# Filler matmuls on the tensor engine, into PSUM bank 3, at the end of each round's edge phase and the start of its node phase

A Trainium2 kernel in raw Bass, reviewed for correctness before it was run.

## The reference

~~~python
import numpy as np
import jax
import jax.numpy as jnp
def _softmax(x, axis=-1):
    return jax.nn.softmax(x, axis=axis)
def _gelu(x):
    return jax.nn.gelu(x, approximate=True)
def _silu(x):
    return jax.nn.silu(x)
def _sigmoid(x):
    return jax.nn.sigmoid(x)
def _layernorm(x, axis=-1, eps=1e-05):
    m = jnp.mean(x, axis=axis, keepdims=True)
    v = jnp.var(x, axis=axis, keepdims=True)
    return (x - m) / jnp.sqrt(v + eps)
def _scatter_add(tgt, idx, src, axis=0):
    return tgt.at[idx].add(src)
def _segment_sum(src, seg, n):
    return jax.ops.segment_sum(src, seg, n)
kernel_name = 'mk_gnn_preln_d2_gnn_r8_b67702'
def setup_inputs(seed: int=0):
    np.random.seed(seed)
    _w = jnp.asarray
    def _rec_inputs():
        import jax
        import jax.numpy as jnp
        _gk = jax.random.key(seed)
        x = -0.0001006 + 1 * jax.random.normal(jax.random.fold_in(_gk, 1), (12500, 96), jnp.float32)
        src = jax.random.randint(jax.random.fold_in(_gk, 2), (200000,), 0, 12500, jnp.int32)
        dst = jax.random.randint(jax.random.fold_in(_gk, 3), (200000,), 0, 12500, jnp.int32)
        _o = jnp.argsort(dst, stable=True)
        src = src[_o]
        dst = dst[_o]
        edge_attr_32 = 0.000196303 + 1.00016 * jax.random.normal(jax.random.fold_in(_gk, 12), (200000, 32), jnp.float32)
        return (x, src, dst, edge_attr_32)
    x, src, dst, edge_attr_32 = _rec_inputs()
    def _L0_gnn_setup():
        import jax, jax.numpy as jnp
        import numpy as np
        N_NODES = 6250
        N_EDGES = 100000
        D_FEAT = 96
        L = 0.5
        key = jax.random.key(seed)
        k1, k2, k3 = jax.random.split(key, 3)
        h = jax.random.normal(k1, (N_NODES, D_FEAT), dtype=jnp.float32)
        src = jax.random.randint(k2, (N_EDGES,), 0, N_NODES, dtype=jnp.int64)
        dst = jax.random.randint(k3, (N_EDGES,), 0, N_NODES, dtype=jnp.int64)
        return {'h': h, 'src': src, 'dst': dst}
    _L0_gnn_all = _L0_gnn_setup()
    _L0_gnn_in = {k: v for k, v in _L0_gnn_all.items() if k in ()}
    del _L0_gnn_all
    def _L1_gnn_setup():
        import jax, jax.numpy as jnp
        import numpy as np
        N, E = (6250, 100000)
        DIN = DOUT = 96
        DE = 32
        def _egnn_conv(x, src, dst, edge_attr, W_msg, W_edge, W_root, b):
            msg = x[src] @ W_msg + edge_attr @ W_edge
            agg = jax.ops.segment_max(msg, dst, num_segments=x.shape[0])
            agg = jnp.where(jnp.isneginf(agg), 0.0, agg)
            return agg + x @ W_root + b
        key = jax.random.key(seed)
        ks = jax.random.split(key, 10)
        rn = lambda k, sh, sc: jax.random.normal(k, sh, jnp.float32) * sc
        return {'X': rn(ks[0], (N, DIN), 1.0), 'edge_index': jax.random.randint(ks[1], (2, E), 0, N, jnp.int32), 'edge_attr': rn(ks[2], (E, DE), 1.0), 'W1_msg': rn(ks[3], (DIN, DOUT), DIN ** (-0.5)), 'W1_edge': rn(ks[4], (DE, DOUT), DE ** (-0.5)), 'W1_root': rn(ks[5], (DIN, DOUT), DIN ** (-0.5)), 'b1': jnp.zeros((DOUT,), jnp.float32), 'W2_msg': rn(ks[6], (DOUT, DOUT), DOUT ** (-0.5)), 'W2_edge': rn(ks[7], (DE, DOUT), DE ** (-0.5)), 'W2_root': rn(ks[8], (DOUT, DOUT), DOUT ** (-0.5)), 'b2': jnp.zeros((DOUT,), jnp.float32)}
    _L1_gnn_all = _L1_gnn_setup()
    _L1_gnn_in = {k: v for k, v in _L1_gnn_all.items() if k in ('W1_msg', 'W1_edge', 'W1_root', 'b1', 'W2_msg', 'W2_edge', 'W2_root', 'b2')}
    del _L1_gnn_all
    return {'x': x, 'src': src, 'dst': dst, 'edge_attr_32': edge_attr_32, 'L1_gnn_W1_msg': _L1_gnn_in['W1_msg'], 'L1_gnn_W1_edge': _L1_gnn_in['W1_edge'], 'L1_gnn_W1_root': _L1_gnn_in['W1_root'], 'L1_gnn_b1': _L1_gnn_in['b1'], 'L1_gnn_W2_msg': _L1_gnn_in['W2_msg'], 'L1_gnn_W2_edge': _L1_gnn_in['W2_edge'], 'L1_gnn_W2_root': _L1_gnn_in['W2_root'], 'L1_gnn_b2': _L1_gnn_in['b2']}
def reference(x, src, dst, edge_attr_32, L1_gnn_W1_msg, L1_gnn_W1_edge, L1_gnn_W1_root, L1_gnn_b1, L1_gnn_W2_msg, L1_gnn_W2_edge, L1_gnn_W2_root, L1_gnn_b2):
    import jax
    import jax.numpy as jnp
    def _L0_gnn_ref(h, src, dst):
        import jax, jax.numpy as jnp
        import numpy as np
        N_NODES = 6250
        N_EDGES = 100000
        D_FEAT = 96
        L = 0.5
        N = h.shape[0]
        deg = jax.ops.segment_sum(jnp.ones_like(dst, dtype=h.dtype), dst, num_segments=N)
        inv_deg = (1.0 / jnp.maximum(deg, 1.0))[:, None]
        def mean_agg(x):
            msg_sum = jax.ops.segment_sum(x[src], dst, num_segments=N)
            return msg_sum * inv_deg
        neigh1 = mean_agg(h)
        neigh2 = mean_agg(neigh1)
        return L * neigh1 + (1.0 - L) * neigh2
    def _L1_gnn_ref(X, edge_index, edge_attr, W1_msg, W1_edge, W1_root, b1, W2_msg, W2_edge, W2_root, b2):
        import jax, jax.numpy as jnp
        import numpy as np
        N, E = (6250, 100000)
        DIN = DOUT = 96
        DE = 32
        def _egnn_conv(x, src, dst, edge_attr, W_msg, W_edge, W_root, b):
            msg = x[src] @ W_msg + edge_attr @ W_edge
            agg = jax.ops.segment_max(msg, dst, num_segments=x.shape[0])
            agg = jnp.where(jnp.isneginf(agg), 0.0, agg)
            return agg + x @ W_root + b
        src, dst = (edge_index[0], edge_index[1])
        c1 = jax.nn.leaky_relu(_egnn_conv(X, src, dst, edge_attr, W1_msg, W1_edge, W1_root, b1))
        c2 = jax.nn.leaky_relu(_egnn_conv(c1, src, dst, edge_attr, W2_msg, W2_edge, W2_root, b2))
        return c2
    edge_index = jnp.stack([src, dst])
    h = jnp.maximum(_layernorm(x, axis=-1), 0.0)
    x = x + _L0_gnn_ref(h, src, dst)
    h = jnp.maximum(_layernorm(x, axis=-1), 0.0)
    x = x + _L1_gnn_ref(h, edge_index, edge_attr_32, L1_gnn_W1_msg, L1_gnn_W1_edge, L1_gnn_W1_root, L1_gnn_b1, L1_gnn_W2_msg, L1_gnn_W2_edge, L1_gnn_W2_root, L1_gnn_b2)
    return x
_drawn_inputs = setup_inputs
def setup_inputs(seed=0):
    import zlib
    import numpy as np
    out = dict(_drawn_inputs(seed))
    spreads = {'L1_gnn_b1': (0.0, 0.308), 'L1_gnn_b2': (0.0, 0.31)}
    factors = {}
    for name, (base, spread) in spreads.items():
        noise = np.random.default_rng([zlib.crc32(name.encode()), seed]).standard_normal(out[name].shape)
        drawn = base * np.exp(spread * noise) if base else spread * noise
        out[name] = jnp.asarray(drawn.astype(out[name].dtype))
    for name, factor in factors.items():
        out[name] = (out[name] * factor).astype(out[name].dtype)
    return out
~~~

## The kernel before

This version passed the check below.

Parts that the change does not touch are left out, as marked.

~~~python
from contextlib import ExitStack
import numpy as np
import concourse.bass as bass
from concourse import mybir
F32 = mybir.dt.float32
BF16 = mybir.dt.bfloat16
I32 = mybir.dt.int32
U32 = mybir.dt.uint32
U8 = mybir.dt.uint8
ALU = mybir.AluOpType
ACT = mybir.ActivationFunctionType
AXIS = mybir.AxisListType
P = 128
N, D = 12500, 96
E, DE = 200000, 32
GRP = 4
GROUPS = -(-E // (P * GRP))
COLS = GROUPS * GRP
SLOTS = P * COLS
RING = 8
UNIT = 2
UNITS = 3
HOTS = 3
SCANS = 3
BLOCK = 32
HALF = BLOCK // 2
PAIR = 16
SIDES = {r: {0: list(range(50, 390, 48)), 1: list(range(44, 390, 48))} for r in (0, 1)}
SIDES |= {r: {0: [55, 110, 164, 219, 274, 330, 383], 1: [70, 146, 223, 298, 374]} for r in (2, 3)}
SWEEPS = -(-GROUPS // RING)
LAST = GROUPS - (SWEEPS - 1) * RING
W = GRP * P
WHOLE = E // P
REST = E - P * WHOLE
ASIDE = {r: {g: (e, b) for e in SIDES[r] for b, g in enumerate(SIDES[r][e])} for r in SIDES}
LISTS = {(0, 0): 32, (1, 0): 32, (0, 1): 64, (1, 1): 64, (2, 0): 96, (3, 0): 96, (2, 1): 112, (3, 1): 112}
ENDING = 32 + len(SIDES[0][0])
TILES = -(-N // P)
LEFT = N - (TILES - 1) * P
CHUNK = 7
CHUNKS = TILES // CHUNK
NPAD = P * TILES
X = D + 2
WIDE = NPAD + P
BIG = float(np.finfo(np.float32).max)
EPS = 1e-5
SLOPE = 0.01
ROUNDS = 4
ARENA = 10464
BANK = 512
PREP_START = 3
PREP_ALL = 21
PREP_MAX = 24
assert CHUNK * CHUNKS == TILES and CHUNKS % 2 == 0 and LAST == RING - 1 and GROUPS % UNIT == 1
assert GRP * (GROUPS - 1) < WHOLE and REST > 0
assert all(2 <= g % RING and RING <= g < GROUPS - 1 for r in ASIDE for g in ASIDE[r])
assert all(len(ASIDE[r]) == sum(map(len, SIDES[r].values())) for r in ASIDE) and ENDING < 64 and len(SIDES[2][0]) <= 16
assert 6 * COLS <= TILES * D and N < NPAD and 2 * SWEEPS == TILES
def known(q):
    return isinstance(q, int)
def after(q, n):
    return q >= n if known(q) else True
def pipeline(engine, body, lag):
    first = 2 + lag + (2 + lag) % 2
    pairs = (CHUNKS - first - 1) // 2
    for k in range(first):
        body(k, k % 2)
    with engine.Fori(0, pairs) as i:
        for s in range(2):
            body(i * 2 + (first + s), s)
    for k in range(first + 2 * pairs, CHUNKS + lag):
        body(k, k % 2)
def has(k, lag):
    return 0 <= k - lag < CHUNKS if known(k) else True
def gnn(nc, x, srcs, order, cur, prev, nxt, cur_r, prev_r, eat, wm1, we1, wr1, b1, wm2, we2, wr2, b2, out):
    with ExitStack() as ctx:
        def sb(name, shape, dt=F32):
            return ctx.enter_context(nc.sbuf_tensor(name, shape, dt))
        def sem(name):
            return ctx.enter_context(nc.semaphore(name))
        def sems(name, of, slots=0):
            one = (lambda n: [sem(f"{n}_slot{s}") for s in range(slots)]) if slots else sem
            return {k: one(f"{name}_{k}") for k in of}
        flags = nc.dram_tensor("flags", (SLOTS,), F32).ap()
        tables = [nc.dram_tensor(f"table{r}", (NPAD, D), F32).ap() for r in range(ROUNDS)]
# ... lines 86 to 105 left out
        def carve(at, shape, dt=F32, parts=P):
            n = int(np.prod(shape[1:]))
            w = n if dt == F32 else n // 2
            v = arena[0:parts, at:at + w]
            v = v if dt == F32 else v.bitcast(dt)
            names = "abcd"[:len(shape) - 1]
            if len(names) > 1:
                v = v.rearrange(f"p ({' '.join(names)}) -> p {' '.join(names)}",
                                **{c: m for c, m in zip(names, shape[1:])})
# ... lines 115 to 125 left out
        spread_c, at = carve(at, [P, 2, CHUNK, P])
        hbuf, at = carve(at, [P, 2, CHUNK, D])
        nout, at = carve(at, [P, 2, CHUNK, D])
        tmp, at = carve(at, [P, CHUNK, D])
        win_f, at = carve(at, [X, 2, CHUNK, P], parts=X)
        assert at <= ARENA
        h_turned_sb = sb("h_turned_sb", [D + 1, P])
        scale = sb("scale", [P, TILES])
        rel_c = sb("rel_c", [P, 2, CHUNK])
        node_rel = sb("node_rel", [P, TILES])
        tile_at = sb("tile_at", [P, TILES])
        stats = sb("stats", [P, 2, CHUNK, 6])
        mv = sb("mv", [P, 2, CHUNK, 2])
        std = sb("std", [P, 2, CHUNK])
        rstd = sb("rstd", [P, 2, CHUNK])
        nbias = sb("nbias", [P, 2, CHUNK])
        eps = sb("eps", [P, 1])
        ident = sb("ident", [P, P])
        ident_b = sb("ident_b", [P, P], BF16)
        upto_b = sb("upto_b", [P, P], BF16)
        ones_b = sb("ones_b", [P, 1], BF16)
        iota_1 = sb("iota_1", [P, P])
        iota_b = sb("iota_b", [P, P], BF16)
        wroot = sb("wroot", [D + 1, 2, D])
        wme = sb("wme", [P, 2, D])
        ps = ctx.enter_context(nc.psum_tensor("ps", [P, 8 * BANK], F32))
        WIN, ROWS, RUNT, COUNT = 0, 2 * BANK, 6 * BANK, 2 * BANK
        IDS = 4 * BANK
        ids = ps[:, IDS:IDS + P]
        SPREAD, TURNED = (4 * BANK, 6 * BANK), (0, 2 * BANK)
        EDGE_ROWS, OWN = 5 * BANK, GRP * D
        PE_LAG = {0: 2, 1: 1, 2: 2, 3: 2}
        LAGS = {0: 1, 1: 2, 2: 1, 3: 1}
        POOL_HOTS = {0: 3, 1: 7, 2: 4, 3: 4}
        rounds, sums, maxima = range(ROUNDS), (0, 1), (2, 3)
        s_dst, s_next, s_src, s_w = sem("dst_in"), sem("next_dst_in"), sem("src_in"), sem("weights_in")
        s_row, flag_row, s_flags = sem("dst_rows_in"), sem("flag_row_steps"), sem("flags_stored")
        s_x = sems("x_in", range(CHUNKS // 2))
        const, xpad = sem("constants_made"), sem("x_padding_made")
        pool_go, dve_go = sem("pool_goes_on"), sem("dve_goes_on")
        prep, cleared = sem("prep_steps"), sem("comp_cleared")
        ranked = sem("ranks_in_psum")
        tail_in = sem("tail_rows_landed")
        side_in = {(r, e): [sem(f"side_rows_landed_{r}_{e}_batch{k}") for k in range(GRP)] for r in (0, 1, 2) for e in SIDES[r]}
        side_in |= {(3, e): side_in[2, e] for e in SIDES[3]}
        s_lists = sem("side_lists_in")
        landed = [sem(f"rows_landed_slot{k}") for k in range(RING)]
        fe_in = sems("flags_and_edge_features_in", maxima, UNITS)
        turned, turned_sb = sems("edge_rows_transposed", maxima), sems("edge_rows_in_feed", maxima)
        ids_ready, ids_placed = sem("node_ids_in_rows"), sem("column_numbers_in_psum")
        hot_ready, picked = sems("onehots_ready", rounds), sems("window_ready", rounds)
        folded = sems("window_in_comp", rounds)
        tile_ready, counted = sem("tile_onehots_ready"), sem("segments_counted")
        count_steps = sem("count_steps")
        rows_ps, scanned = sems("rows_in_psum", maxima), sems("scanned", maxima)
        runT_ps, runT_sb = sems("running_transposed", maxima), sems("running_in_sbuf", maxima)
        wins = sems("windows_copied", rounds)
        win_ps, win_sb = sems("windows_transposed", rounds), sems("windows_in_sbuf", rounds)
        spread_1h, spread_ps = sems("spread_onehots_of_pool", rounds), sems("nodes_in_psum", rounds)
        spread_1h_dve = sems("spread_onehots_of_dve", [r for r in rounds if POOL_HOTS[r] < CHUNK])
        rel_ready, stepA = sems("node_rel_ready", rounds), sems("node_steps", rounds)
        stats_done, aggr_done, std_done = (sems(n, (0, 1)) for n in ("stats_done", "aggr_done", "std_done"))
        rstd_done, nbias_done, normed = (sems(n, (0, 1)) for n in ("rstd_done", "nbias_done", "normed"))
        h_staged, h_ps, h_sb = sem("h_tiles_staged"), sem("h_tiles_transposed"), sem("h_transposes_in_sbuf")
        act_go = sem("act_goes_on")
        root_ps, root_sb = sem("root_tiles_in_psum"), sem("root_tiles_in_sbuf")
        tstored = sems("table_stored", rounds, 2)
        out_stored = sem("output_stored")
        STEPS = {0: 4, 1: 2, 2: 2, 3: 3}
        READ = {0: 3, 1: 1, 2: 1, 3: 1}
        def table_view(t, q):
            return t[bass.ds(q * (CHUNK * P), CHUNK * P), :].rearrange("(t p) d -> p t d", p=P)
        def chunk(buffer, q):
            return buffer[:, bass.ds(q * (CHUNK * D), CHUNK * D)].rearrange("p (t d) -> p t d", t=CHUNK)
        def came(r, slot):
            return 16 * sum(min(WHOLE - g * GRP, GRP) for k in range(r) for g in range(slot, GROUPS, RING) if g not in ASIDE[k])
        def sweeps(r, body):
            for i in range(SWEEPS):
                seen = {seat: sum(g // RING < i and g % RING == seat for g in ASIDE[r]) for seat in range(RING)}
                body(i, RING if i < SWEEPS - 1 else LAST, seen, {g % RING: ASIDE[r][g] for g in ASIDE[r] if g // RING == i})
        def side_rows(engine, r, e, b, q, n):
            k, p0 = q // P, q % P
            at = LISTS[r, e] + b
            for p, byte in enumerate(numbers(engine.engine, low[at:at + 1, q:q + n], (N - 1) * (4 * D)), p0):
                engine.dma_start(side[p:p + 1, e, k, 0:D].bitcast(U8), row_of(r, byte)).then_inc(side_in[r, e][k], 16)
        def tail_rows(engine, r):
            first = GRP * (GROUPS - 1)
            for p0 in range(0, REST, BLOCK):
                at = (WHOLE - first) * P + p0
                for p, byte in enumerate(numbers(engine.engine, low[ENDING:ENDING + 1, at:at + BLOCK], (N - 1) * (4 * D)), p0):
                    engine.dma_start(tail[p:p + 1, 0, 0:D].bitcast(U8), row_of(r, byte)).then_inc(tail_in, 16)
        def row_of(r, byte):
            return table_bytes[r][bass.ds(byte, 4 * D)].rearrange("(a n) -> a n", a=1)
        def side_sums(engine, r, e):
            for s in range(2):
                engine.wait_ge(tstored[r][s], 16 * (CHUNKS // 2))
# ... lines 222 to 235 left out
        def _(sp):
# ... lines 237 to 245 left out
            for q in range(CHUNKS):
                sp.wait_ge(normed[0], q + 1)
                sp.dma_start(table_view(tables[0], q), hbuf[:, q % 2]).then_inc(tstored[0][q % 2], 16)
                if q % 2 == 0 and 3 + q // 2 < CHUNKS // 2:
                    load_x(3 + q // 2)
                elif q == 1:
# ... lines 252 to 255 left out
            for r, e in ((0, 0), (0, 1), (2, 0), (2, 1)):
                for b, g in enumerate(SIDES[r][e]):
                    at = LISTS[r, e] + b
                    sp.dma_start(low[at:at + 1, 0:W], order[g:g + 1, :]).then_inc(s_lists, 16)
            sp.dma_start(low[ENDING:ENDING + 1, 0:W], order[GROUPS - 1:GROUPS, :]).then_inc(s_lists, 16)
            def store_table(r):
                with sp.Fori(0, CHUNKS // 2) as i:
                    for s in range(2):
# ... lines 264 to 266 left out
                        elif r == 1:
                            sp.wait_ge(normed[1], k + 1)
                        else:
                            sp.wait_ge(stepA[2], k * STEPS[2] + STEPS[2])
                        sp.dma_start(table_view(tables[r + 1], k), nout[:, s] if r == 0 else chunk(root, k)).then_inc(tstored[r + 1][s], 16)
            def load_units(r):
                def unit(t):
                    u, n = t % UNITS, min(UNIT, GROUPS - t * UNIT)
                    if t >= UNITS:
                        sp.wait_ge(scanned[r], (t - UNITS + 1) * UNIT)
# ... lines 277 to 283 left out
                for b, g in enumerate(SIDES[r][0]):
                    first = (SIDES[r][0][b - 1] + 1) // UNIT + 2 if b else UNITS - 1
                    while t < first:
                        unit(t)
                        t += 1
                    if b:
                        sp.wait_ge(turned[r], SIDES[r][0][b - 1] + 1)
                    share = (g - 2) // UNIT - first
                    for t in range(first, first + share):
                        unit(t)
                        for h in range((t - first) * (W // HALF) // share, (t - first + 1) * (W // HALF) // share):
                            side_rows(sp, r, 0, b, h * HALF, HALF)
                    t += 1
                    if b == 0:
                        tail_rows(sp, r)
                for t in range(t, -(-GROUPS // UNIT)):
                    unit(t)
            side_sums(sp, 0, 0)
# ... lines 302 to 322 left out
        def _(pool):
            pool.memset(ident[:], 0.0).then_inc(const, 1)
            pool.memset(ident_b[:], 0.0).then_inc(const, 1)
            pool.memset(upto_b[:], 1.0).then_inc(const, 1)
            pool.memset(ones_b[:], 1.0).then_inc(const, 1)
            pool.wait_ge(const, 4)
            for eye in (ident, ident_b):
                pool.affine_select(out=eye[:], in_=eye[:], compare_op=ALU.not_equal, fill=1.0, base=0,
                                   pattern=[[-1, P]], channel_multiplier=1).then_inc(const, 1)
# ... lines 332 to 334 left out
            pool.affine_select(out=upto_b[:], in_=upto_b[:], compare_op=ALU.is_gt, fill=0.0, base=0,
                               pattern=[[0, P]], channel_multiplier=1).then_inc(const, 1)
            for to, w, step, first in ((iota_1, P, 1, 1), (iota_b, P, 1, 0), (tile_at, TILES, P, 0)):
                pool.iota(to[:], pattern=[[step, w]], base=first, channel_multiplier=0,
                          allow_small_or_imprecise_dtypes=True).then_inc(const, 1)
            pool.memset(comp[:], 0.0).then_inc(cleared, 1)
            pool.wait_ge(s_src, 16)
# ... lines 342 to 373 left out
        def _(act):
# ... lines 375 to 399 left out
            for r in range(ROUNDS):
                def copy_rows(g):
                    act.wait_ge(turned[r], g + 1)
                    at = g % UNIT * W
                    act.copy(feed[0:D, g // UNIT % UNITS, at:at + W], ps[0:D, EDGE_ROWS:EDGE_ROWS + W]).then_inc(turned_sb[r], 1)
                def copy_running(g):
                    act.wait_ge(runT_ps[r], g + 1)
                    if g >= SCANS:
                        act.wait_ge(picked[r], g - (SCANS - 1))
                    act.copy(runT[:, g % SCANS].rearrange("p k d -> p (k d)"),
                             ps[:, RUNT + g % 2 * BANK:RUNT + g % 2 * BANK + GRP * D]).then_inc(runT_sb[r], 1)
                def own_part(i, j):
                    past = (r - 2) * TILES + i * 2
                    def root_tile(t):
                        return root[:, (t % TILES) * D:(t % TILES + 1) * D]
                    def own(g):
                        return RUNT + g % 2 * BANK + OWN
                    def stage(t):
                        if t:
                            act.wait_ge(h_ps, t)
                        act.copy(h_tile[:], root_tile(t)).then_inc(h_staged, 1)
                    def turn(t, g):
                        act.wait_ge(h_ps, t + 1)
                        if t:
                            act.wait_ge(root_ps, t)
                        act.copy(h_turned_sb[0:D, :], ps[0:D, own(g):own(g) + P]).then_inc(h_sb, 1)
                    def take(t, g):
                        act.wait_ge(root_ps, t + 1)
                        act.copy(root_tile(t), ps[:, own(g):own(g) + D]).then_inc(root_sb, 1)
                    if j == 0:
                        stage(past)
# ... lines 431 to 439 left out
                def edge_maxima():
                    ahead = None
                    copy_rows(0)
                    for g in range(GROUPS):
                        own_part(g // RING, g % RING)
                        if g + 1 < GROUPS:
                            copy_rows(g + 1)
                        copy_running(g)
                        ahead = fetch_pair(g, ahead)
                    own_part(SWEEPS - 1, RING - 1)
                def fetch_pair(g, ahead):
                    b = sum(at <= g for at in SIDES[r][1])
                    if b == len(SIDES[r][1]):
                        return None
                    first = (SIDES[r][1][b - 1] + 1) // 2 * 2 if b else 2
                    at = (g - first) // 2 * PAIR
                    if g < first or at >= W:
                        return None
                    assert first + 2 * (W // PAIR) <= SIDES[r][1][b]
                    if g == first and b:
                        act.wait_ge(turned[r], SIDES[r][1][b - 1] + 1)
                    of = LISTS[r, 1] + b
# ... lines 462 to 467 left out
                if r:
                    act.wait_ge(win_sb[r - 1], CHUNKS)
                    act.wait_ge(stepA[r - 1], CHUNKS * STEPS[r - 1])
                else:
                    act.wait_ge(const, 11)
                    act.wait_ge(prep, PREP_ALL)
                act.copy(ids, iota_b[:, :]).then_inc(ids_placed, 1)
                if r in sums:
                    side_sums(act, r, 1)
                else:
                    edge_maxima()
                if r == 0:
# ... lines 480 to 484 left out
                def windows_of(k, s, starts):
                    w = X if r == 0 else D
                    if after(k, 2):
                        act.wait_ge(win_ps[r], k - 1)
# ... lines 489 to 496 left out
                def nodes(k, s):
                    if known(k) and k == 0:
                        if r:
                            stage_rel(0, 0)
                        first = starts_of(0)
                        act.wait_ge(folded[r], COLS)
                        windows_of(0, 0, first)
                        windows_of(1, 1, starts_of(1))
                    if not known(k) or k + 2 < CHUNKS:
                        coming = starts_of(k + 2)
                    if r != 1 and has(k, 0):
                        act.wait_ge(win_ps[r], k + 1)
                        if after(k, 2):
                            act.wait_ge(spread_ps[r], k - 1)
                        w = X if r == 0 else D
                        act.copy(win_c[:, s, :, 0:w], ps[:, TURNED[s]:TURNED[s] + CHUNK * P].rearrange("p (t c) -> p t c", c=P)[:, :, 0:w]
                                 ).then_inc(win_sb[r], 1)
                    if r == 1 and has(k, 2):
                        deviation(1, k - 2, s)
                    if r and (not known(k) or k + 1 < CHUNKS):
                        stage_rel(k + 1, 1 - s)
                    if not known(k) or k + 2 < CHUNKS:
                        windows_of(k + 2, s, coming)
                    if r == 1 and has(k, 2):
                        norm(1, k - 2, s)
                pipeline(act, nodes, LAGS[r])
        @block.tensor
        def _(pe):
            pe.wait_ge(const, 11)
            pe.wait_ge(prep, PREP_START)
            for a in range(0, COLS, BANK):
                b = min(a + BANK, COLS)
                pe.matmul(ps[:, a:b], upto_b[:, :], start_b[:, a:b], start=True, stop=True)
            for a in range(0, COLS, BANK):
                b = min(a + BANK, COLS)
                m = pe.matmul(ps[0:1, 4 * BANK + a:4 * BANK + b], ones_b[:, :], start_b[:, a:b], start=True, stop=True)
            m.then_inc(ranked, 1)
            for r in range(ROUNDS):
                def gathered(g, i, j, seen, here):
                    if j in here:
                        e, b = here[j]
                        for k in range(GRP):
                            pe.wait_ge(side_in[r, e][k], (b + 1 + (len(SIDES[2][e]) if r == 3 else 0)) * (P * 16))
                        return [side[:, e, k] for k in range(GRP)]
                    got = [rows[:, j, k] for k in range(GRP)]
                    held = GRP
                    if g == GROUPS - 1:
                        pe.wait_ge(tail_in, (r + 1) * (16 * REST))
                        held = WHOLE - g * GRP
                        got[held:] = [tail[:, k] for k in range(GRP - held)]
                    pe.wait_ge(landed[j], (i - seen[j]) * (16 * GRP) + (16 * held + came(r, j)))
                    return got
                def sum_windows(i, n, seen, here):
                    w = X if r == 0 else D
                    for j in range(n):
                        g = i * RING + j
                        pe.wait_ge(hot_ready[r], g + 1)
                        if r == 0:
                            pe.wait_ge(ids_ready, g + 1)
                        got = gathered(g, i, j, seen, here)
                        if after(g, 2):
                            pe.wait_ge(folded[r], g * GRP - GRP)
                        at = WIN + j % 2 * BANK
                        for k in range(GRP):
                            m = pe.matmul(ps[0:w, at + k * P:at + (k + 1) * P], got[k][:, 0:w], hot[:, g % HOTS, k, :],
                                          start=True, stop=True)
                        m.then_inc(picked[r], 1)
                        if r == 0:
                            pe.wait_ge(tile_ready, g + 1)
                            last = known(g) and g == GROUPS - 1
                            pe.matmul(ps[0:1, COUNT:COUNT + GRP * TILES], ones_b[:, :],
                                      tile_hot[:, g % HOTS].rearrange("p k t -> p (k t)"),
                                      start=(known(g) and g == 0), stop=last, skip_group_check=True).then_inc(counted, 1)
                def turn_rows(g, i, j, seen, here):
                    got = gathered(g, i, j, seen, here)
                    if g:
                        pe.wait_ge(turned_sb[r], g)
                    for k in range(GRP):
                        at = EDGE_ROWS + k * P
                        m = pe.transpose(ps[0:D, at:at + P], got[k][:, 0:D], ident[:, :])
                    m.then_inc(turned[r], 1)
                def product(g):
                    u, q = g // UNIT % UNITS, g % UNIT
                    if q == 0:
                        pe.wait_ge(fe_in[r][u], (g // (UNIT * UNITS) + 1) * 32)
                    pe.wait_ge(turned_sb[r], g + 1)
                    if g >= 2:
                        pe.wait_ge(scanned[r], g - 1)
                    at = ROWS + g % 2 * BANK
                    pe.matmul(ps[0:D, at:at + W], wme[:, r - 2, :], feed[:, u, q * W:(q + 1) * W],
                              start=True, stop=True).then_inc(rows_ps[r], 1)
                def back(g):
                    pe.wait_ge(scanned[r], g + 1)
                    if g >= 2:
                        pe.wait_ge(runT_sb[r], g - 1)
                    own_part(g)
                    for k in range(GRP):
                        at = RUNT + g % 2 * BANK + k * D
                        m = pe.transpose(ps[:, at:at + D], run[:, g % SCANS, k * P:(k + 1) * P], ident[0:D, 0:D])
                    m.then_inc(runT_ps[r], 1)
                def pick(g):
# ... lines 598 to 601 left out
                    for k in range(GRP):
                        at = WIN + g % 2 * BANK + k * P
                        m = pe.matmul(ps[0:D, at:at + P], runT[:, g % SCANS, k, :], hot[:, g % HOTS, k, :],
                                      start=True, stop=True)
                    m.then_inc(picked[r], 1)
                def own_part(g):
                    past = (r - 2) * TILES + g // RING * 2
                    at = RUNT + g % 2 * BANK + OWN
                    def turn(t):
                        pe.wait_ge(h_staged, t + 1)
                        pe.transpose(ps[0:D, at:at + P], h_tile[:, :], ident[:, :]).then_inc(h_ps, 1)
                    def multiply(t):
                        pe.wait_ge(h_sb, t + 1)
                        pe.matmul(ps[:, at:at + D], h_turned_sb[:, :], wroot[:, r - 2, :],
                                  start=True, stop=True).then_inc(root_ps, 1)
                    if g % RING == 0 and past:
                        pe.wait_ge(root_sb, past)
                    if g % RING == 1:
# ... lines 620 to 622 left out
                    if g % RING == 4:
                        turn(past + 1)
                    if g % RING == 5:
                        pe.wait_ge(root_sb, past + 1)
                    if g % RING == 6:
                        multiply(past + 1)
                def max_windows(i, n, seen, here):
                    for j in range(n):
                        g = i * RING + j
                        if g:
                            product(g - 1)
                            if g >= 2:
                                pick(g - 2)
                        turn_rows(g, i, j, seen, here)
                        if g:
                            back(g - 1)
                if r in sums:
                    pe.wait_ge(prep, PREP_ALL)
                    sweeps(r, sum_windows)
                else:
                    if r == 2:
                        pe.wait_ge(s_w, 16 * 8)
                    sweeps(r, max_windows)
                    product(GROUPS - 1)
                    pick(GROUPS - 2)
                    back(GROUPS - 1)
                    pick(GROUPS - 1)
                pe.wait_ge(folded[r], COLS)
                w = X if r == 0 else D
                lag = PE_LAG[r]
                def nodes(k, s):
                    if has(k, 0):
                        pe.wait_ge(wins[r], k * CHUNK + CHUNK)
                        if after(k, 2):
                            pe.wait_ge(win_sb[r], k - 1)
                        for j in range(CHUNK):
                            at = TURNED[s] + j * P
                            m = pe.transpose(ps[:, at:at + w], win_f[0:w, s, j, :], ident[0:w, 0:w])
                        m.then_inc(win_ps[r], 1)
                    if has(k, lag):
                        q, qs = k - lag, (s + lag) % 2
                        pe.wait_ge(win_sb[r], q + 1)
                        pe.wait_ge(spread_1h[r], q * POOL_HOTS[r] + POOL_HOTS[r])
                        if r in spread_1h_dve:
                            pe.wait_ge(spread_1h_dve[r], q * (CHUNK - POOL_HOTS[r]) + (CHUNK - POOL_HOTS[r]))
                        if after(q, 2):
                            pe.wait_ge(stepA[r], (q - 2) * STEPS[r] + READ[r])
                        at_spread = SPREAD[qs]
                        for j in range(CHUNK):
                            m = pe.matmul(ps[:, at_spread + j * P:at_spread + j * P + w], spread_c[:, qs, j, :],
                                          win_c[:, qs, j, 0:w], start=True, stop=True)
                        m.then_inc(spread_ps[r], 1)
                pipeline(pe, nodes, max(LAGS[r], PE_LAG[r]))
        @block.vector
        def _(dve):
            steps = [0]
            def step(ins):
                steps[0] += 1
                ins.then_inc(prep, 1)
                dve.wait_ge(prep, steps[0])
            dve.memset(low[LISTS[2, 0]:P, 0:W], 0).then_inc(xpad, 1)
            dve.memset(xs[LEFT // 32 * 32:P, (TILES - 1) * D:], 0.0).then_inc(xpad, 1)
            step(dve.memset(eps[:], EPS))
            def stats_of(k, q, s):
                if after(q, 2):
                    dve.wait_ge(nbias_done[k], q - 1)
                    dve.wait_ge(std_done[k], q - 1)
                dve.sem_inc(dve_go, 1)
                for j in range(CHUNK):
# ... lines 692 to 705 left out
            for q in range(CHUNKS + 1):
                if q < CHUNKS:
                    if q % 2 == 0:
                        dve.wait_ge(s_x[q // 2], 32 if q == CHUNKS - 2 else 16)
                    stats_of(0, q, q % 2)
                if q:
# ... lines 712 to 719 left out
            dve.wait_ge(ranked, 1)
            step(dve.tensor_copy(relf, ps[:, 0:COLS]))
            step(dve.tensor_copy(meta[:, 0, :], relf))
            incl = part[3][0:1]
            tot = ps[0:1, 4 * BANK:4 * BANK + COLS]
            dve.wait_ge(const, 11)
            step(dve.tensor_tensor_scan(incl, iota_1[0:1, 0:1].to_broadcast([1, COLS]), tot, 0.0, ALU.mult, ALU.add))
# ... lines 727 to 734 left out
            step(dve.tensor_copy(tail[:, :, D + 1], node1[:, WHOLE:COLS]))
            dve.wait_ge(s_lists, 16 * (len(ASIDE[0]) + len(ASIDE[2]) + 1))
            for at, n in ((LISTS[0, 0], len(SIDES[0][0]) + 1), (LISTS[0, 1], len(SIDES[0][1])), (LISTS[2, 0], P - LISTS[2, 0])):
                step(dve.tensor_scalar(low[at:at + n, 0:W], low[at:at + n, 0:W], float(4 * D), None, ALU.mult))
            assert steps[0] == PREP_ALL
            for r in range(ROUNDS):
                def hots(g, slot):
                    if after(g, HOTS):
                        dve.wait_ge(picked[r], g - (HOTS - 1))
                    at = bass.ds(g * GRP, GRP)
                    rel = meta[:, 0 if r in sums else 1, at].unsqueeze(2).to_broadcast([P, GRP, P])
                    dve.tensor_tensor(hot[:, g % HOTS], ids.unsqueeze(1).to_broadcast([P, GRP, P]), rel, ALU.is_equal).then_inc(hot_ready[r], 1)
                    if r == 0:
# ... lines 748 to 752 left out
                def fold(g, slot):
                    w = X if r == 0 else D
                    dve.wait_ge(picked[r], g + 1)
                    for j, at in enumerate(numbers(dve.engine, base[0:1, bass.ds(g * GRP, GRP)])):
                        if not (known(g) and g * GRP + j == 0):
                            dve.wait_ge(folded[r], g * GRP + j)
                        win = comp[0:w, bass.ds(at, P)]
                        of = WIN + slot % 2 * BANK + j * P
                        dve.tensor_tensor(win, win, ps[0:w, of:of + P], ALU.add).then_inc(folded[r], 1)
                def scan(g):
                    u, q = g // UNIT % UNITS, g % UNIT
# ... lines 764 to 768 left out
                    if g:
                        dve.wait_ge(scanned[r], g)
                    initial = run[:, (g - 1) % SCANS, W - 1:W] if g else 0.0
                    at = ROWS + g % 2 * BANK
                    dve.tensor_tensor_scan(run[:, g % SCANS], flag_u[:, u, q * W:(q + 1) * W], ps[0:D, at:at + W], initial,
                                           ALU.min, ALU.max).then_inc(scanned[r], 1)
                def windows(g, slot):
                    dve.wait_ge(picked[r], g + 1)
                    for j, at in enumerate(numbers(dve.engine, base[0:1, bass.ds(g * GRP, GRP)])):
                        if not (known(g) and g == 0 and j == 0):
                            dve.wait_ge(folded[r], g * GRP + j)
                        of = WIN + slot % 2 * BANK + j * P
                        dve.tensor_copy(comp[0:D, bass.ds(at, P)], ps[0:D, of:of + P]).then_inc(folded[r], 1)
                def stage_ids(g, j, here):
                    if after(g, RING):
                        dve.wait_ge(picked[0], g - (RING - 1))
                    to = side[:, here[j][0]] if j in here else rows[:, j]
                    dve.tensor_copy(to[:, :, D + 1], node1[:, bass.ds(g * GRP, GRP)]).then_inc(ids_ready, 1)
                def add_windows(i, n, seen, here):
                    for j in range(n):
                        g = i * RING + j
                        if not (known(g) and g + 2 >= GROUPS):
                            hots(g + 2, j + 2)
                            if r == 0:
                                stage_ids(g + 2, (j + 2) % RING, here if j + 2 < RING else {})
                        fold(g, j)
                def run_maxima(i, n, seen, here):
# ... lines 796 to 830 left out
                if r == 0:
                    dve.wait_ge(counted, GROUPS)
                    count = ps[0:1, COUNT:COUNT + GRP * TILES].rearrange("p (k t) -> p t k", k=GRP)
                    dve.tensor_reduce(counts[:], count, AXIS.X, ALU.add).then_inc(count_steps, 1)
# ... lines 835 to 907 left out
_INS = ["x", "srcs", "order", "cur", "prev", "nxt", "cur_r", "prev_r", "eat", "W1_msg", "W1_edge", "W1_root", "b1",
        "W2_msg", "W2_edge", "W2_root", "b2"]
def kernel(x, src, dst, edge_attr_32, L1_gnn_W1_msg, L1_gnn_W1_edge, L1_gnn_W1_root, L1_gnn_b1,
# ... lines 911 to 926 left out
    for name, value in zip(_INS, values):
        a = np.ascontiguousarray(value)
        arrays[f"in_{name}"] = a
        args.append(nc.dram_tensor(f"in_{name}", a.shape, mybir.dt.from_np(a.dtype), kind="ExternalInput").ap())
    args.append(nc.dram_tensor("out_0", (N, D), F32, kind="ExternalOutput").ap())
# ... lines 932 to 935 left out
~~~

## The change

The change aims to keep the PE array's clock up while the tensor engine would otherwise wait at the hand-over from edge groups to node chunks. A helper `spin(n)` issues n fp32 identity-by-identity matmuls into a bank that holds nothing live at that point. It is called in the last groups of the sum rounds, once before the wait on `folded[r]`, and at the first two node chunks through the `IDLE` table. The products are never read, and no semaphore count changes.

~~~diff
--- before.py
+++ after.py
@@ -149,8 +149,9 @@
         wroot = sb("wroot", [D + 1, 2, D])
         wme = sb("wme", [P, 2, D])
         ps = ctx.enter_context(nc.psum_tensor("ps", [P, 8 * BANK], F32))
         WIN, ROWS, RUNT, COUNT = 0, 2 * BANK, 6 * BANK, 2 * BANK
+        SPARE = 3 * BANK
         IDS = 4 * BANK
         ids = ps[:, IDS:IDS + P]
         SPREAD, TURNED = (4 * BANK, 6 * BANK), (0, 2 * BANK)
         EDGE_ROWS, OWN = 5 * BANK, GRP * D
@@ -190,8 +191,9 @@
         act_go = sem("act_goes_on")
         root_ps, root_sb = sem("root_tiles_in_psum"), sem("root_tiles_in_sbuf")
         tstored = sems("table_stored", rounds, 2)
         out_stored = sem("output_stored")
+        IDLE = {r: [(6, 0), (1, 0)] for r in rounds}
         STEPS = {0: 4, 1: 2, 2: 2, 3: 3}
         READ = {0: 3, 1: 1, 2: 1, 3: 1}
         def table_view(t, q):
             return t[bass.ds(q * (CHUNK * P), CHUNK * P), :].rearrange("(t p) d -> p t d", p=P)
@@ -530,8 +532,11 @@
             for a in range(0, COLS, BANK):
                 b = min(a + BANK, COLS)
                 m = pe.matmul(ps[0:1, 4 * BANK + a:4 * BANK + b], ones_b[:, :], start_b[:, a:b], start=True, stop=True)
             m.then_inc(ranked, 1)
+            def spin(n):
+                for _ in range(n):
+                    pe.matmul(ps[:, SPARE:SPARE + P], ident[:, :], ident[:, :], start=True, stop=True)
             for r in range(ROUNDS):
                 def gathered(g, i, j, seen, here):
                     if j in here:
                         e, b = here[j]
@@ -566,8 +571,10 @@
                             last = known(g) and g == GROUPS - 1
                             pe.matmul(ps[0:1, COUNT:COUNT + GRP * TILES], ones_b[:, :],
                                       tile_hot[:, g % HOTS].rearrange("p k t -> p (k t)"),
                                       start=(known(g) and g == 0), stop=last, skip_group_check=True).then_inc(counted, 1)
+                        if known(g) and g >= GROUPS - 7:
+                            spin(7 if g < GROUPS - 1 else 0)
                 def turn_rows(g, i, j, seen, here):
                     got = gathered(g, i, j, seen, here)
                     if g:
                         pe.wait_ge(turned_sb[r], g)
@@ -646,12 +653,15 @@
                     product(GROUPS - 1)
                     pick(GROUPS - 2)
                     back(GROUPS - 1)
                     pick(GROUPS - 1)
+                spin(8)
                 pe.wait_ge(folded[r], COLS)
                 w = X if r == 0 else D
                 lag = PE_LAG[r]
                 def nodes(k, s):
+                    first, second = IDLE[r][k] if known(k) and k < len(IDLE[r]) else (0, 0)
+                    spin(first)
                     if has(k, 0):
                         pe.wait_ge(wins[r], k * CHUNK + CHUNK)
                         if after(k, 2):
                             pe.wait_ge(win_sb[r], k - 1)
@@ -660,8 +670,9 @@
                             m = pe.transpose(ps[:, at:at + w], win_f[0:w, s, j, :], ident[0:w, 0:w])
                         m.then_inc(win_ps[r], 1)
                     if has(k, lag):
                         q, qs = k - lag, (s + lag) % 2
+                        spin(second)
                         pe.wait_ge(win_sb[r], q + 1)
                         pe.wait_ge(spread_1h[r], q * POOL_HOTS[r] + POOL_HOTS[r])
                         if r in spread_1h_dve:
                             pe.wait_ge(spread_1h_dve[r], q * (CHUNK - POOL_HOTS[r]) + (CHUNK - POOL_HOTS[r]))
~~~

## The check

The check is the build for the chip, then a run in the instruction-level simulator with its race detector on. The run must end, and the outputs must be finite and agree with the reference within bounds. The ways it can end:

A. it passes
B. a data race: two accesses to the same memory (SBUF, PSUM or DRAM) that nothing orders, a PSUM bank conflict among them
C. a semaphore race: a wait that different increments can meet, or an increment or clear that is not ordered with a wait and can change what the wait sees
D. deadlock or hang: instructions wait on each other for ever, whether the build finds the cycle, the simulator stops, or the run times out
E. NaN or inf turns up in an output or on the way
F. wrong values: finite, but they differ from the reference by more than the check allows
G. a read of memory that was never written or still holds another tile's data, or an access out of bounds
H. the build refuses the kernel: no space, an operand or instruction that the hardware rules do not allow, or a check of the builder such as low-precision accumulation
I. the chip stops the program with an error

## The review, before the run

**What is written.** `spin` writes `ps[:, SPARE:SPARE + P]`, columns 1536 to 1663, all in bank 3. The name says spare, but bank 3 has three other uses:
- The rank matmuls fill `ps[:, 0:COLS]`. COLS is 391·4 = 1564, so 28 of its columns lie in bank 3.
- `ROWS + g % 2 * BANK` is bank 3 for odd g in rounds 2 and 3.
- `TURNED[1]` is columns 1024 to 1919, so its blocks j = 4, 5, 6 lie in bank 3, and j = 4 starts exactly at 1536.

**Rank data against spin.** The vector engine reads it in `step(dve.tensor_copy(relf, ps[:, 0:COLS]))`, which increments `prep`. In the sum rounds the tensor engine runs `pe.wait_ge(prep, PREP_ALL)` before any group. The first spin comes at g = 384, after that wait. Closed.

**ROWS against spin (rounds 2, 3).** The last odd group is 389, and its reader is `scan(389)`. `spin(8)` follows `back(GROUPS - 1)`, which waits for `scanned[r]` ≥ 391. Every scan has finished by then. Closed.

**TURNED[1] of the previous round.** Chunk 13 (s = 1) is the last to use it. PE ends every node phase with `pe.wait_ge(win_sb[r], q + 1)` at q = 13, that is 14. All reads of the bank are therefore over before the next round. For r = 1 the reading engine is not shown, but the same semaphore already guards reuse of the slot at k + 2.

**TURNED[1] of this round.** `IDLE` gives 6 fillers at k = 0 and 1 at k = 1, each before that chunk's transposes. The k = 1 transposes overwrite column 1536 onward after the filler, on the same engine. The reader waits for `win_ps[r]` ≥ 2, incremented by the last transpose. The Trainium skill's TensorE page says matmuls complete in program order. The old code relies on that too, since only the last of each batch carries `then_inc`. An entry at k = 2 or later would have hit a `TURNED[1]` still being copied; the table stops at k = 1.

**Other engines at the same time, by bank.** During the spins the vector engine, in the lines shown, reads WIN (0, 1), `ids` (4) and COUNT (2, columns 1024 to 1415). The scalar engine reads OWN (6) and then, outside round 1, `TURNED[0]`, columns 0 to 895 (0, 1). None of these is bank 3.

**Accumulation.** COUNT stays open across all of round 0, with start only at g = 0. Each filler uses `start=True`. The skill's PSUM page limits the cleared bits to the 2 KiB bank written. COUNT takes 392 columns of bank 2, so its sums keep their bits. No open group lives in bank 3.

**Semaphores.** `spin` has no wait and no increment. `m` in each batch still names the right last instruction, since no spin falls between a loop and its `m.then_inc`. No new cycle of waits is possible.

**Trips and Python values.** In the sum rounds g is an int from `range(SWEEPS)`, so 384 to 389 spin 7 each and 390 spins 0. In `pipeline` the first index after the prologue is 4, so k = 0 and 1 are ints. In the loop `known(k)` is false and short-circuits the index. `second` is always 0.

**Operands.** `ident` is a separate fp32 [128,128] tensor outside the arena, made before `const` reaches 11, on which PE waits. The output is 128 columns in one bank. Identity times identity is finite and never read.

**Least trust.** The omitted vector and scalar lines could use bank 3 as scratch between the COUNT reduction and the first chunk, where the spins run unsynchronised with them. The named regions give no sign of it, and that work appears to run in SBUF tensors such as `counts` and `node_rel`. A second, smaller doubt is back-to-back same-address writes on PE in the race detector. The COUNT accumulation already writes the same addresses in every group, with no wait on PE that covers the preceding COUNT matmul.

Chances: A 90, B 5, C 1, D 1, E 0.5, F 1, G 0.5, H 1, I 0.

Forecast: A

## The result

The version passed the check. It also gave the right result on a Trainium2 chip.

## An earlier try

An earlier version of this change failed with a data race:

~~~text
PsumBankConflict: PSUM bank conflict (core 0): DVE READ(ps) and the earlier PE WRITE(ps) both use PSUM bank 3, partitions 0-31, and nothing orders them: the earlier instruction is PE instruction #3855 and engine DVE is only synchronized with PE instructions through #3851. Two engines may not access one 2048-byte PSUM bank within the same 32-partition quadrant at the same time, reads included and whether or not their bytes overlap (here partitions 0-127 on PE and 0-127 on DVE): the bank is one single-ported RAM per partition and the hardware does not arbitrate. On trn2 the NEFF runs to completion and NRT reports TRAINIUM_NC_ERROR_TYPE_PSUM_COLLISION (NRT_EXEC_COMPLETED_WITH_ERR, code 1004), a colliding read can return corrupted data and a colliding Activation or DVE write is mostly dropped; measured for every pairing of a PE write, an Activation read or write and a DVE read or write in one block, clean across quadrants and across banks. Order the two with a semaphore wait, or put them on different banks. (neuron-cc's scheduler fences such pairs, in a pass concourse does not run; Tile serializes the accesses to each PSUM bank.)
[cut]
~~~

From that version to this one:

~~~diff
--- before.py
+++ after.py
@@ -186,19 +186,19 @@
         spread_1h_dve = sems("spread_onehots_of_dve", [r for r in rounds if POOL_HOTS[r] < CHUNK])
         rel_ready, stepA = sems("node_rel_ready", rounds), sems("node_steps", rounds)
         stats_done, aggr_done, std_done = (sems(n, (0, 1)) for n in ("stats_done", "aggr_done", "std_done"))
         rstd_done, nbias_done, normed = (sems(n, (0, 1)) for n in ("rstd_done", "nbias_done", "normed"))
         h_staged, h_ps, h_sb = sem("h_tiles_staged"), sem("h_tiles_transposed"), sem("h_transposes_in_sbuf")
         act_go = sem("act_goes_on")
         root_ps, root_sb = sem("root_tiles_in_psum"), sem("root_tiles_in_sbuf")
         tstored = sems("table_stored", rounds, 2)
         out_stored = sem("output_stored")
-        IDLE = {r: [(6, 0), (1, 4), (4, 0)] if r == 1 else [(6, 0), (1, 0)] for r in rounds}
+        IDLE = {r: [(6, 0), (1, 0)] for r in rounds}
         STEPS = {0: 4, 1: 2, 2: 2, 3: 3}
         READ = {0: 3, 1: 1, 2: 1, 3: 1}
         def table_view(t, q):
             return t[bass.ds(q * (CHUNK * P), CHUNK * P), :].rearrange("(t p) d -> p t d", p=P)
         def chunk(buffer, q):
             return buffer[:, bass.ds(q * (CHUNK * D), CHUNK * D)].rearrange("p (t d) -> p t d", t=CHUNK)
         def came(r, slot):
             return 16 * sum(min(WHOLE - g * GRP, GRP) for k in range(r) for g in range(slot, GROUPS, RING) if g not in ASIDE[k])
         def sweeps(r, body):
~~~

## Why

The fillers write columns 1536 to 1663 of `ps`, in bank 3, with no wait and no increment of their own. They hold only if every other use of that bank is finished, or not yet begun, wherever they stand.

**The earlier try decides the narrowest place.** Its only printed difference is round 1's table, `[(6, 0), (1, 4), (4, 0)]`.
- `TURNED[1]` starts at column 1024. Its blocks j = 4, 5, 6 are columns 1536 to 1919, in bank 3.
- In round 1 `PE_LAG` is 1, so at k = 1 the `second` count runs straight after chunk 1's transposes and their `m.then_inc(win_ps[r], 1)`. The reader is released there and nothing orders the four fillers against it.
- The `first` count of 4 at k = 2 stands before any wait on chunk 1's copy. The wait after it, `pe.wait_ge(win_sb[r], k - 1)`, asks for 1, which covers chunk 0 only.

The tool named a DVE read of bank 3, with the vector engine synchronized through #3851 and the PE write at #3855. Counting PE matmuls and transposes from 1 in issue order (8 rank matmuls, 2,208 in round 0, 1,614 in round 1 before its chunks, then 6 + 7 + 1 + 7) makes #3851 the last transpose of chunk 1 in round 1, which signals `win_ps`. #3855 is then the last of the four fillers of the `second` count at k = 1, so that entry fits the report. The `first` count at k = 2 would be #3863 to #3866. The entries were also a danger to values: column 1536 is where block j = 4 of chunk 1 lies, so a filler before its copy would put identity there (not run alone).

**Why the remaining entries hold.** At k = 0 and k = 1 the fillers come before chunk 1's transposes. Chunk 0 is in columns 0 to 895, banks 0 and 1. Chunk 1's transposes overwrite the filler later on the same engine, and `win_ps` rises after the last. The previous round is closed by `pe.wait_ge(win_sb[r], q + 1)` at q = 13, which asks for 14, every chunk.

**Rank data.** COLS is 1564, so 28 rank columns lie in bank 3. `step(dve.tensor_copy(relf, ps[:, 0:COLS]))` reads them, and `pe.wait_ge(prep, PREP_ALL)` precedes round 0's groups. A filler placed directly after `m.then_inc(ranked, 1)` would overwrite them or meet that read (not run).

**ROWS in rounds 2 and 3.** Group 389 is the last whose product goes to bank 3. In the trip g = 390, `product(389)` is followed by `back(389)`, which waits for `scanned[r]` at 390. `spin(8)` comes after the sweeps and after `back(390)`. A filler between `product(389)` and `back(389)` could overwrite the product's first 128 columns before the scan has read them (not run).

**COUNT.** It takes 392 columns of bank 2, with an open accumulation over round 0. The skill's PSUM page says a first matmul clears bits over its whole 2 KiB bank. `SPARE = 3 * BANK` keeps the fillers out. In bank 2, even on free columns, a filler in the last groups would have made the next count matmul overwrite its partial sums (not run).

**Trips.** In the sum rounds, groups 384 to 389 issue seven fillers each and 390 issues none. The prologue of `pipeline` runs k = 0 to 3 as integers, so both table entries are reached, and the loop's symbolic k gets `(0, 0)`.

The passing run covers the omitted lines too. No timing is shown, so whether the fillers keep the array clock up is open.

## On a chip

The result states that this version also gave the right output on a Trainium2 chip. The tool message of the earlier try says that the hardware does not arbitrate bank conflicts, so the ordering traced above is needed there as well. Nothing shown measures speed, so the purpose of the fillers remains unproved.

## The review in hindsight

The forecast was right. The deciding step was to expand `TURNED[1]` to columns 1024 to 1919 and see that "j = 4 starts exactly at 1536", so that the bank called spare is live in the node phase. From there it placed the table entries against chunk 1's transposes and `win_ps`.

Its remark that an entry at k = 2 or later "would have hit a `TURNED[1]` still being copied; the table stops at k = 1" describes one of the two places taken out of the earlier try.

One small flaw remains. "k = 2 or later" is too broad: in round 1 at k = 3 the preceding trip has already waited for `win_sb[1]` at 2, so chunk 1 is copied before a `first` filler there. The flaw does not change the answer. "`second` is always 0" is right and disposes of the other dangerous place without naming it: in round 1 at k = 1 that slot stands directly after chunk 1's transposes.

For ROWS it named `back(GROUPS - 1)` as the closing wait. That holds, although `back(389)` already closes bank 3.

## What to carry to other kernels

When dummy work is put into a "spare" PSUM bank, list every region that reaches into it in every phase, expanding each base by its full width. Check that the dummy stands both after a wait proving that the bank's last reader is done and before the writes that refill it, and that it is ordered against those writes; a spot just after the increment that releases the reader is unsafe, as the earlier try shows. A wait that proves the other buffer of a pair free does not cover this one if its count stops before this one's last reader. Check also that no accumulation is open in the dummy's bank, since a starting matmul clears the written-bits of the whole bank in the quadrants it writes.
